# A change to a kernel

A Trainium2 kernel in raw Bass. Each change is traced through the code before it is run; then its result is given, and at the end why.

## The inputs

From the reference program:

~~~python
kernel_name = 'mk_adj_ffn_d2_adj_r2_6a599c'
~~~

The reference program's inputs, by name, type and shape:

~~~text
x: float32 [128, 128, 128]
adj: int32 [128, 128, 128]
L0_gnn_W: float32 [128, 128]
L0_gnn_a_1: float32 [128, 1]
L0_gnn_a_2: float32 [128, 1]
L0_gnn_a_12: float32 [128, 128]
L0_gnn_W_1: float32 [128, 128]
L0_gnn_W_2: float32 [128, 128]
L0_ffn_gate_w: float32 [128, 8]
L0_ffn_gate_b: float32 [8]
L0_ffn_w1: float32 [8, 128, 512]
L0_ffn_b1: float32 [8, 512]
L0_ffn_w2: float32 [8, 512, 128]
L0_ffn_b2: float32 [8, 128]
L1_gnn_W: float32 [128, 128]
L1_gnn_a: float32 [2, 128]
L1_gnn_bias: float32 [128]
L1_ffn_W_gat: float32 [128, 16]
L1_ffn_att_src: float32 [4, 4]
L1_ffn_att_dst: float32 [4, 4]
L1_ffn_b_gat: float32 [16]
L1_ffn_ln_gamma: float32 [16]
L1_ffn_ln_beta: float32 [16]
L1_ffn_W1: float32 [4, 128, 256]
L1_ffn_b1: float32 [4, 256]
L1_ffn_W2: float32 [4, 256, 128]
L1_ffn_b2: float32 [4, 128]
L1_ffn_edge_index: int32 [2, 524288]
~~~

## The kernel

This version passes the check below. Parts that the changes do not touch are left out, as marked.

~~~python
import math
from contextlib import ExitStack
import concourse.bass as bass
from concourse import mybir
ALU = mybir.AluOpType
ACT = mybir.ActivationFunctionType
F32 = mybir.dt.float32
BF16 = mybir.dt.bfloat16
I32 = mybir.dt.int32
U32 = mybir.dt.uint32
AX_X = mybir.AxisListType.X
P = 128
GRAPHS = NODES = FEAT = 128
PER = 4
GROUPS = GRAPHS // PER
WIDE = PER * FEAT
EPS = 1e-5
SLOPE = 0.2
TOKENS = GRAPHS * NODES
EXPERTS = 8
HIDDEN = 512
HC = HIDDEN // P
CAPACITY = (5 * TOKENS + 4 * EXPERTS - 1) // (4 * EXPERTS)
SLOT_GROUPS = CAPACITY // WIDE
EDGES = 524288
COLS = EDGES // P
LOG_COLS = COLS.bit_length() - 1
LOG_EDGES = EDGES.bit_length() - 1
NODE_BIT = TOKENS
LOG_NODES = TOKENS.bit_length() - 1
KEY_INSIDE = 1 << 28
KEY_CLAMPED = 2 << 28
KEY_DROPPED = 3 << 28
FAN = 64
SEARCHES = 2 * NODES
HEADS = 4
TOP_EXPERTS = 4
GAT = HEADS * TOP_EXPERTS
ROW = GAT + HEADS
TAB = ROW + HEADS
WINDOW = 24
PART_TILES = 16
PART = PART_TILES * P
BLOCK = 2 * PART
BLOCKS_MAX = EDGES // BLOCK + 1
UNIT = 4
UNITS = GRAPHS // UNIT
TURNS = 2 * P
ADJ_SLOTS = 4
CLEAR = 640
SLOT = FEAT + 2
NO_TOKEN = 2 * TOKENS
ARENA = 12032
HIDDEN1 = 256
HC1 = HIDDEN1 // P
BIG = 1e30
def ge(engine, semaphore, value):
    if isinstance(value, int) and value <= 0:
        return
    engine.wait_ge(semaphore, value)
def across(ap, n):
    return bass.AP(ap.tensor, 0, [[0, P], [1, n]])
def pipeline(engine, first, step, total=GROUPS, after=0):
    for n in range(first, 4):
        step(n, n % 4)
    with engine.Fori(1, total // 4 - 1) as turn:
        for u in range(4):
            step(turn * 4 + u, u)
    for n in range(total - 4, total + after):
        step(n, n % 4)
def live(n, total=GROUPS):
    return not isinstance(n, int) or 0 <= n < total
def normalise(act, out, x, rstd, shift, g):
    for u in range(PER):
        b = g * PER + u
        last = act.activation(out[:, u, :], x[:, bass.ds(b, 1), :].rearrange("p o f -> p (o f)"), ACT.Identity,
                              bias=shift[:, bass.ds(b, 1)], scale=rstd[:, bass.ds(b, 1)])
    return last
def bn(dve, stats, x, g):
    for v in range(PER):
        q = g * PER + v
        last = dve.bn_stats(stats[:, bass.ds(q, 1), :].rearrange("p o s -> p (o s)"), x[:, bass.ds(q, 1), :].rearrange("p o f -> p (o f)"))
    return last
class Norm:
    def __init__(self, sem, tag, stats, scratch, rstd, shift):
        self.made, self.rooted, self.done = (sem(f"norm_{n}_{tag}") for n in ("step", "root", "done"))
        self.stats, self.scratch, self.rstd, self.shift = stats, scratch, rstd, shift
    def dve_before_root(self, dve):
        s, t = self.scratch, self.stats
        even, odd = t[:, :, 1], t[:, :, 4]
        dve.tensor_tensor(s[:, 0, :], even, odd, ALU.subtract).then_inc(self.made, 1)
        dve.wait_ge(self.made, 1)
        dve.scalar_tensor_tensor(s[:, 1, :], s[:, 0, :], 0.25, s[:, 0, :], ALU.mult, ALU.mult).then_inc(self.made, 1)
        dve.wait_ge(self.made, 2)
        dve.tensor_tensor(s[:, 0, :], t[:, :, 2], t[:, :, 5], ALU.add).then_inc(self.made, 1)
        dve.wait_ge(self.made, 3)
        dve.scalar_tensor_tensor(s[:, 2, :], s[:, 0, :], 1.0 / FEAT, s[:, 1, :], ALU.mult, ALU.add).then_inc(self.made, 1)
        dve.wait_ge(self.made, 4)
        dve.tensor_scalar(s[:, 2, :], s[:, 2, :], EPS, None, ALU.add).then_inc(self.made, 1)
    def act_root(self, act):
        act.wait_ge(self.made, 5)
        act.activation(self.scratch[:, 1, :], self.scratch[:, 2, :], ACT.Sqrt).then_inc(self.rooted, 1)
    def dve_behind_root(self, dve):
        s, t = self.scratch, self.stats
        dve.wait_ge(self.rooted, 1)
        dve.reciprocal(self.rstd[:, :], s[:, 1, :]).then_inc(self.made, 1)
        dve.tensor_tensor(s[:, 0, :], t[:, :, 1], t[:, :, 4], ALU.add).then_inc(self.made, 1)
        dve.wait_ge(self.made, 7)
        dve.scalar_tensor_tensor(self.shift[:, :], s[:, 0, :], -0.5, self.rstd[:, :], ALU.mult, ALU.mult).then_inc(self.done, 1)
class Attention:
    def __init__(self, sem, layer, x, masked, stats, rstd, shift, ident, w, view, small, banks, masked_s, key_made):
        def s(name):
            return sem(f"g{layer}_{name}")
        self.first = layer == 0
        self.x, self.masked, self.stats, self.rstd, self.shift, self.ident, self.w = x, masked, stats, rstd, shift, ident, w
        self.sides = 2 if self.first else 1
        self.feat, self.featT = view(0, 2, PER, FEAT), view(1024, 2, PER, NODES)
# ... lines 118 to 126 left out
        self.normed, self.turned, self.featT_s, self.asked, self.queries_s, self.righted, self.right_s = map(
            s, ("normed", "turned", "featT", "asked", "queries", "righted", "right"))
# ... lines 129 to 133 left out
    def act(self, act):
        pipeline(act, -4, lambda n, u: self.act_step(act, n, u), after=1)
# ... lines 136 to 173 left out
    def pe(self, pe):
        pipeline(pe, -3, lambda n, u: self.pe_step(pe, n, u))
    def pe_step(self, pe, n, u):
# ... lines 177 to 214 left out
            if live(a):
                f = self.featT[:, (u + 3) % 2, :, :]
                pe.wait_ge(self.featT_s, a + 1)
                if self.first:
                    ge(pe, self.queries_s, a)
                    pe.matmul(self.b_queries[:, :, :], w["bilinear"], f, start=True, stop=True).then_inc(self.asked, 1)
                ge(pe, self.right_s, a)
                for v in range(PER):
                    last = pe.matmul(self.b_right[:, v, :, :], f[:, v, :], w["other"], start=True, stop=True)
                last.then_inc(self.righted, 1)
    def dve_held(self, dve, m):
# ... lines 226 to 230 left out
        for v in range(PER):
# ... lines 232 to 234 left out
            else:
                q = self.x[:, m * PER + v, :]
                last = dve.scalar_tensor_tensor(q, self.b_near[:, v, :], self.share[:, v:v + 1], q, ALU.mult, ALU.add)
        last.then_inc(self.held if self.first else self.updated, 1)
    def dve_scores(self, dve, b):
        if not live(b):
            return
        dve.wait_ge(self.low_s, b + 1)
        ge(dve, self.exped, b - 1)
        dve.tensor_tensor(self.score[:, b % 2, :, :], self.b_score[:, :, :], self.low[:, :, :], ALU.max).then_inc(self.score_s, 1)
        dve.wait_ge(self.score_s, b + 1)
        dve.tensor_reduce(self.below[:, b % 2, :], self.score[:, b % 2, :, :], AX_X, ALU.max, negate=True).then_inc(self.below_s, 1)
    def dve_biased(self, dve, a):
        if not live(a):
            return
        dve.wait_ge(self.righted, a + 1)
        ge(dve, self.out_s, a - 3)
        dve.tensor_tensor(self.right[:, a % 4, :, 0, :], self.b_right[:, :, 0, :],
                          self.w["bias"].unsqueeze(1).to_broadcast([P, PER, FEAT]), ALU.add).then_inc(self.right_s, 1)
    def dve_updated(self, dve, m):
        if not live(m):
            return
        mine = self.x[:, m * PER:(m + 1) * PER, :]
        if self.first:
            dve.wait_ge(self.grown_s, m + 1)
            dve.scalar_tensor_tensor(self.out[:, :, :], self.grown[:, :, :], -1.0, self.out[:, :, :], ALU.add, ALU.max).then_inc(self.elu, 1)
            dve.wait_ge(self.elu, m + 1)
            dve.tensor_tensor(mine, mine, self.out[:, :, :], ALU.add).then_inc(self.updated, 1)
        dve.wait_ge(self.updated, m + 1)
        bn(dve, self.stats, self.x, m).then_inc(self.stats_s, 1)
class Projection:
    def __init__(self, sem, tag, x, rstd, shift, ident, weight, cols, into, view, banks, lo=0, turned_in=(0, 1), put_in=(2, 3)):
        self.feat, self.featT = view(lo, 2, PER, FEAT), view(lo + 1024, 2, PER, NODES)
        self.b_featT, self.b_out = ([banks[:, k, :].rearrange("p (v i) -> p v i", v=PER) for k in pair] for pair in (turned_in, put_in))
        self.ahead = len(set(turned_in))
        self.normed, self.turned, self.featT_s, self.projected, self.kept = (
            sem(f"{tag}_{n}") for n in ("normed", "turned", "featT", "projected", "kept"))
        self.x, self.rstd, self.shift, self.ident, self.weight, self.cols, self.into = x, rstd, shift, ident, weight, cols, into
    def act(self, act):
        pipeline(act, -2, lambda n, u: self.act_step(act, n, u))
    def act_step(self, act, n, u):
            a, f = n + 1, n + 2
            if live(a):
                act.wait_ge(self.turned, a + 1)
                ge(act, self.projected, a - 1)
                act.activation(self.featT[:, (u + 1) % 2, :, :], self.b_featT[(u + 1) % 2][:, :, :], ACT.Copy).then_inc(self.featT_s, 1)
            if live(f):
                ge(act, self.turned, f - 1)
                normalise(act, self.feat[:, u % 2, :, :], self.x, self.rstd, self.shift, f).then_inc(self.normed, 1)
    def pe(self, pe):
        pipeline(pe, -1, lambda n, u: self.pe_step(pe, n, u))
    def pe_step(self, pe, n, u):
            a = n + 1
            if live(a):
                pe.wait_ge(self.normed, a + 1)
                ge(pe, self.featT_s, a - self.ahead + 1)
                for v in range(PER):
# ... lines 292 to 299 left out
    def dve(self, dve, n):
        dve.wait_ge(self.projected, n + 1)
        dve.tensor_scalar(self.into[:, n * PER:(n + 1) * PER, :], self.b_out[n % 2][:, :, 0:self.cols], 1.0, None, ALU.mult).then_inc(self.kept, 1)
def front(nc, sem, a, x, stats, scratch, rstd, shift, masked, tab, W, fills, ident, ones, upto, row_id, wanted, counted, found,
          keys_dram, slots_dram, rows_dram, edges_dram, ids_dram, table_dram):
    with ExitStack() as ctx:
        def sb(name, shape, dt=F32):
            return ctx.enter_context(nc.sbuf_tensor(name, shape, dt))
# ... lines 308 to 319 left out
        b1, b2 = sb("b1", [P, 2, HC]), sb("b2", [1, 2, FEAT])
        banks = ctx.enter_context(nc.psum_tensor("banks", [P, 8, 512], F32))
        def view(lo, *shape):
            flat = arena[:, lo:lo + math.prod(shape)]
            names = "abcde"[:len(shape)]
            return flat.rearrange(f"p ({' '.join(names)}) -> p {' '.join(names)}", **dict(zip(names, shape)))
# ... lines 326 to 329 left out
            sem(f"sort_{n}") for n in ("step", "half_ready", "turned", "copied", "sorted", "keys_out", "ids", "ids_out"))
# ... lines 331 to 341 left out
        LAG, CHUNK = 12, GROUPS // 4
# ... lines 343 to 353 left out
        route, exped, ranked, ordered, routed = (sem(f"route_{n}") for n in ("step", "exp", "ranked", "order", "done"))
        sent_feat = view(8944, 2, PER, SLOT)
        sent_normed, sent = sem("sent_normed"), (sem("sent_even"), sem("sent_odd"))
        STEPS = EXPERTS * SLOT_GROUPS
        w1, w2 = view(9984, 2, HIDDEN), view(11008, 2, HC, FEAT)
        RING = 5
        rows = [view(7168 + k * PER * SLOT, PER, SLOT) for k in range(RING)]
        rowsT, hid, res = view(1024, 2, WIDE), view(2048, 2, HC, WIDE), view(6144, 2, PER, FEAT)
        b_rowsT = banks[:, 0, :].rearrange("p (r i) -> p r i", r=PER)
        b_hid, b_res = banks[:, 1:4, :], banks[:, 4:6, :].rearrange("p u (r i) -> p u r i", r=PER)
# ... lines 364 to 371 left out
        BATCH, SEARCH = 8, 8
        def rank_views():
            free = from_to["sorted"][1]
            def part_of(lo, *shape):
                names = "abcd"[:len(shape)]
                return free[:, lo:lo + math.prod(shape)].rearrange(f"p ({' '.join(names)}) -> p {' '.join(names)}", **dict(zip(names, shape)))
            hot_node = free[:, 0:BATCH * P].bitcast(BF16).rearrange("p (u c j) -> p u c j", u=2, c=BATCH)
            hot_graph = free[:, BATCH * P:3 * BATCH * P].bitcast(BF16).rearrange("p (u c j) -> p u c j", u=2, c=BATCH)
            lo = 3 * BATCH * P
            return (hot_node, hot_graph, part_of(lo, 3 * P), part_of(lo + 3 * P, 3 * P).bitcast(I32), part_of(lo + 6 * P, 2, FAN),
                    part_of(lo + 7 * P, 2, FAN).bitcast(I32))
        held, whole, below = (adjacent[:, c, 0:2 * P].bitcast(F32) for c in range(3))
        b_held, b_upto, b_whole = (banks[:, k, 0:2 * P] for k in (0, 1, 2))
        span_s, rank, hot, counted_s, summed, ranked_s = (sem(f"rank_{n}") for n in ("span", "step", "hot", "counted", "summed", "done"))
        flat_adj = adjacent[:, :, :].rearrange("p c f -> p (c f)").bitcast(F32)
        fetched = flat_adj[:, 0:2 * SEARCH * FAN].rearrange("p (u c f) -> p u c f", u=2, c=SEARCH)
        before = flat_adj[:, 2 * SEARCH * FAN:3 * SEARCH * FAN].rearrange("p (c f) -> p c f", c=SEARCH)
        fetched_s, compared, looked = (sem("fetched_even"), sem("fetched_odd")), sem("compared"), sem("looked")
        HALF, LEVELS, BLOCKS = COLS // 2, LOG_EDGES - LOG_COLS, COLS // P
        THERE_AFTER = {1: -1, 2: 4, 3: 10, 4: 17, 5: 24, 6: 31}
        BACK_AFTER = {1: 0, 2: 5, 3: 11, 4: 18, 5: 26, 6: 33}
        FIRST_THERE, FIRST_BACK = 20, 22
        ROW_STEPS = 1 + 2 * ((LOG_COLS - 1) // 2) + 1
        from_to = {}
        block = ctx.enter_context(nc.Block())
        REPEAT = 16
        def clears(table):
            return -(-(math.prod(table.shape) // P) // (CLEAR * REPEAT))
        def clear(sp, table, done):
            flat = table.rearrange("(p r) d -> p (r d)", p=P)
            width = math.gcd(flat.shape[1], CLEAR)
            for c in range(clears(table)):
                part = flat[:, c * CLEAR * REPEAT:min((c + 1) * CLEAR * REPEAT, flat.shape[1])].rearrange("p (r w) -> p r w", w=width)
                sp.dma_start(part, zeros[:, 0:width].unsqueeze(1).to_broadcast(list(part.shape))).then_inc(done, 16)
        @block.vector
        def _(dve):
            steps = [0]
            def step(ins):
                ins.then_inc(made, 1)
                steps[0] += 1
            def join():
                dve.wait_ge(made, steps[0])
            def link(ins):
                step(ins)
                join()
            def both_ways(k, j, a, b):
                c, m, n = 1 << j, 1 << (k - 1 - j), COLS >> (k + 1)
                va = a[:, :].rearrange("p (n d m t c) -> p n d m t c", n=n, d=2, m=m, t=2, c=c)
                vb = b[:, :].rearrange("p (n d m t c) -> p n d m t c", n=n, d=2, m=m, t=2, c=c)
                for d in (0, 1):
                    ops = (ALU.max, ALU.min) if d else (ALU.min, ALU.max)
                    for t in (0, 1):
                        step(dve.tensor_tensor(vb[:, :, d, :, t, :], va[:, :, d, :, 0, :], va[:, :, d, :, 1, :], ops[t]))
                join()
            def upwards(a, b, c):
                va = a.rearrange("p (m t c) -> p m t c", t=2, c=c)
                vb = b.rearrange("p (m t c) -> p m t c", t=2, c=c)
                for t, op in ((0, ALU.min), (1, ALU.max)):
                    step(dve.tensor_tensor(vb[:, :, t, :], va[:, :, 0, :], va[:, :, 1, :], op))
                join()
# ... lines 432 to 478 left out
            def advance(count):
                for _ in range(count):
                    next(sorter, None)
# ... lines 482 to 525 left out
            def link2(ins):
                ins.then_inc(route, 1)
                asked[0] += 1
                dve.wait_ge(route, asked[0])
            def wide(ap):
                return ap.unsqueeze(2).to_broadcast([P, GRAPHS, EXPERTS])
            def each(ap):
                return ap.unsqueeze(1).to_broadcast([P, GRAPHS, EXPERTS])
# ... lines 534 to 538 left out
            L = logits[:, :, :]
# ... lines 540 to 567 left out
            def combine(n):
                dve.wait_ge(came[n % 2], 16 * (n // 2 + 1))
                mine = x[:, n * PER:(n + 1) * PER, :]
                dve.tensor_tensor(mine, mine, got[:, n % 2, :, :], ALU.add).then_inc(added, 1)
                dve.wait_ge(added, n + 1)
                bn(dve, stats, x, n).then_inc(got_stats, 1)
# ... lines 574 to 597 left out
            dve.tensor_copy(held[:, :], b_held).then_inc(rank, 1)
            dve.wait_ge(summed, 2)
            rows_f = found[:, 1, :]
            link(dve.tensor_copy(whole[:, :], b_whole))
# ... lines 602 to 615 left out
            def search():
                n = searched[0]
                searched[0] += 1
                cols = slice(n * SEARCH, (n + 1) * SEARCH)
                dve.wait_ge(fetched_s[n % 2], 16 * SEARCH * (n // 2 + 1))
                dve.tensor_tensor(before[:, :, :], fetched[:, n % 2, :, :],
                                  wanted[:, cols].unsqueeze(2).to_broadcast([P, SEARCH, FAN]), ALU.is_lt).then_inc(compared, 1)
                dve.wait_ge(compared, n + 1)
                dve.tensor_reduce(counts[:, cols], before[:, :, :], AX_X, ALU.add).then_inc(looked, 1)
                dve.wait_ge(looked, n + 1)
            for n in range(-3, GROUPS + 1):
# ... lines 627 to 656 left out
        def _(sp):
            sp.dma_start(ping[:, :].bitcast(I32), a["edges"][0, :].rearrange("(p f) -> p f", p=P)).then_inc(edges_in, 16)
            sp.dma_start(pong[:, :].bitcast(I32), a["edges"][1, :].rearrange("(p f) -> p f", p=P)).then_inc(edges_in, 16)
            sp.dma_start(gat_w[:, 0:GAT], a["gat_w"]).then_inc(gat_in, 16)
            sp.dma_start(att[:, :, :], bass.AP(a["att"].tensor, 0, [[0, P], [1, 2 * GAT]]).rearrange("p (a c) -> p a c", a=2)).then_inc(gat_in, 16)
            sp.dma_start(x[:, :, :], a["x"]).then_inc(x_in, 16)
            sp.dma_start(gate_w[:, :], a["gate_w"]).then_inc(gate_in, 16)
# ... lines 664 to 697 left out
        def _(pe):
            def there_or_back(n):
                pe.wait_ge(half_ready, n + 1)
                for k in range(4):
                    ge(pe, copied, 4 * n + k - 1)
                    for v in range(PER):
                        blk = n % 2 * BLOCKS // 2 + k * PER + v
                        last = pe.transpose(banks[:, 6 + k % 2, v * P:(v + 1) * P], from_to[n][0][:, blk * P:(blk + 1) * P], ident)
                    last.then_inc(turned, 1)
            def turns(level, half):
                for h in (0, 1):
                    there_or_back(4 * level + 2 * half + h)
# ... lines 710 to 714 left out
            for lhs, to in ((upto, incl), (ones, total)):
                for h in (0, 1):
                    cols = slice(h * part_g, (h + 1) * part_g)
                    pe.matmul(to[:, cols, :], lhs[:, :], chosen[:, cols, :], start=True, stop=True).then_inc(ranked, 1)
            turns(0, 0)
            turns(0, 1)
            def turn_rows(m):
                pe.wait_ge(rows_in[m % RING], 16 * (m // RING + 1))
                ge(pe, rowsT_s, m)
                for r in range(PER):
                    last = pe.transpose(b_rowsT[:, r, :], rows[m % RING][:, r, 0:FEAT], ident)
                last.then_inc(rows_turned, 1)
            def hidden(m):
                e = m // SLOT_GROUPS
                pe.wait_ge(w_in[e % 2], 64 * (e // 2 + 1))
                pe.wait_ge(rowsT_s, m + 1)
                for c in range(HC):
                    at = m * HC + c
                    ge(pe, hid_s, at - 2)
                    pe.matmul(b_hid[:, at % 3, :], w1[:, e % 2, c * P:(c + 1) * P], rowsT[:, m % 2, :], start=True, stop=True).then_inc(hid_mm, 1)
            def results(n):
                e = n // SLOT_GROUPS
                pe.wait_ge(hid_s, (n + 1) * HC)
                ge(pe, res_s, n - 1)
                pe.matmul(b_res[:, n % 2, :, :], ones[0:1, :], b2[:, e % 2, :].unsqueeze(1).to_broadcast([1, PER, FEAT]), start=True, stop=False)
                for r in range(PER):
                    for c in range(HC):
                        last = pe.matmul(b_res[:, n % 2, r, :], hid[:, n % 2, c, r * P:(r + 1) * P], w2[:, e % 2, c, :], start=False,
                                         stop=(r == PER - 1 and c == HC - 1))
                last.then_inc(res_mm, 1)
# ... lines 745 to 766 left out
            pe.wait_ge(rank, 1)
            pe.matmul(b_upto, upto[:, :], held[:, :], start=True, stop=True).then_inc(summed, 1)
            pe.matmul(b_whole, ones[:, :], held[:, :], start=True, stop=True).then_inc(summed, 1)
            pe.wait_ge(ranked_s, 1)
            pe.wait_ge(gat_made, 2)
# ... lines 772 to 775 left out
        def _(act):
            def there_or_back(n):
                for k in range(4):
                    at = n % 2 * HALF + k * 512
                    act.wait_ge(turned, 4 * n + k + 1)
                    act.activation(from_to[n][1][:, at:at + 512], banks[:, 6 + k % 2, :], ACT.Copy).then_inc(copied, 1)
            def turns(level, half):
                for h in (0, 1):
                    there_or_back(4 * level + 2 * half + h)
# ... lines 785 to 803 left out
            def copy_rows(m):
                act.wait_ge(rows_turned, m + 1)
                ge(act, hid_mm, (m - 1) * HC)
                act.activation(rowsT[:, m % 2, :], b_rowsT[:, :, :].rearrange("p r i -> p (r i)"), ACT.Copy).then_inc(rowsT_s, 1)
                if m >= 4:
                    act.wait_ge(res_out[m % 2], 16 * PER * ((m - 4) // 2 + 1))
                act.activation(token_of[:, m % 4, :].unsqueeze(2), rows[m % RING][:, :, FEAT:FEAT + 1], ACT.Copy, bias=float(NO_TOKEN), scale=-1.0).then_inc(token_s, 1)
            def grow(n):
                e = n // SLOT_GROUPS
                act.wait_ge(w_in[e % 2], 64 * (e // 2 + 1))
                ge(act, res_mm, n - 1)
                for c in range(HC):
                    at = n * HC + c
                    act.wait_ge(hid_mm, at + 1)
                    act.activation(hid[:, n % 2, c, :], b_hid[:, at % 3, :], ACT.Relu, bias=b1[:, e % 2, c:c + 1]).then_inc(hid_s, 1)
            def result(n):
                act.wait_ge(res_mm, n + 1)
                if n >= 2:
                    act.wait_ge(res_out[n % 2], 16 * PER * (n // 2))
                for r in range(PER):
                    last = act.activation(res[:, n % 2, r, :], b_res[:, n % 2, r, :], ACT.Copy, scale=rows[n % RING][:, r, FEAT + 1:SLOT])
                last.then_inc(res_s, 1)
# ... lines 826 to 848 left out
        def _(pool):
# ... lines 850 to 858 left out
            def load(e):
                h = e % 2
                for to, of in ((w1[:, h, :], a["w1"]), (w2[:, h, :, :], a["w2"]), (b1[:, h, :], a["b1T"])):
                    pool.dma_start(to, of[e]).then_inc(w_in[h], 16)
                pool.dma_start(b2[:, h, :], bass.AP(a["b2"].tensor, e * FEAT, [[0, 1], [1, FEAT]])).then_inc(w_in[h], 16)
            load(0)
            load(1)
            pool.wait_ge(slots_clear, clears(slots_dram) * 16)
            pool.wait_ge(routed, 1)
            for n in range(GROUPS):
                pool.wait_ge(sent_normed, n + 1)
                for v in range(PER):
                    q = n * PER + v
                    pool.indirect_dma_start(slots_dram, bass.IndirectOffsetOnAxis(send[:, q:q + 1], 0), sent_feat[:, n % 2, v, :], None,
                                            bounds_check=EXPERTS * CAPACITY - 1, oob_is_err=False).then_inc(sent[n % 2], 16)
            pool.wait_ge(unwritten, clears(rows_dram) * 16)
            for n in range(STEPS):
                pool.wait_ge(res_s, n + 1)
                pool.wait_ge(token_s, n + 1)
                for r in range(PER):
                    pool.indirect_dma_start(rows_dram, bass.IndirectOffsetOnAxis(token_of[:, n % 4, r:r + 1], 0), res[:, n % 2, r, :], None,
                                            bounds_check=TOKENS - 1, oob_is_err=False).then_inc(res_out[n % 2], 16)
                if (n + 1) % SLOT_GROUPS == 0 and n // SLOT_GROUPS + 2 < EXPERTS:
                    load(n // SLOT_GROUPS + 2)
# ... lines 883 to 886 left out
            for n in range(SEARCHES // SEARCH):
                if n >= 2:
                    pool.wait_ge(looked, n - 1)
                for c in range(SEARCH):
                    q = n * SEARCH + c
                    pool.indirect_dma_start(fetched[:, n % 2, c, :], None, keys_dram,
                                            bass.IndirectOffsetOnAxis(row_ids[:, q:q + 1], 0)).then_inc(fetched_s[n % 2], 16)
def edges_and_experts1(nc, sem, a, x, rstd, shift, node, found, counted, source_ids, row_id, table_dram, edges_dram, out, ident, ones):
    E = TOP_EXPERTS
    SPAN = UNIT * NODES
    ROOT_GUESS = float(0x5F3759DF)
    with ExitStack() as ctx:
        def sb(name, shape, dt=F32):
            return ctx.enter_context(nc.sbuf_tensor(name, shape, dt))
        def ps(name, shape):
            return ctx.enter_context(nc.psum_tensor(name, shape, F32))
# ... lines 903 to 907 left out
        reached, through, plan_f = sb("reached", [P, UNITS]), sb("through", [P, 4]), sb("plan_f", [P, 4])
# ... lines 909 to 916 left out
        sc, hide = sb("win_score", [P, UNIT, WINDOW, HEADS]), sb("win_hide", [P, UNIT, WINDOW])
        newtop, fade = sb("win_top", [P, UNIT, HEADS]), sb("win_fade", [P, UNIT, HEADS])
        msg, got, sums, adv = sb("win_msg", [P, UNIT, WINDOW, GAT]), sb("win_got", [P, UNIT, GAT]), sb("win_sums", [P, UNIT, HEADS]), sb("win_adv", [P, UNIT])
        gat_b, gamma, beta = sb("gat_b", [P, GAT]), sb("gat_gamma", [P, GAT]), sb("gat_beta", [P, GAT])
        whole, agg, square = sb("gat_whole", [P, UNIT, HEADS]), sb("gat_agg", [P, UNIT, GAT]), sb("gat_square", [P, UNIT, GAT])
        mean, var, root, half = (sb(f"gat_{n}", [P, UNIT]) for n in ("mean", "var", "root", "half"))
        s4, one, two, val = (sb(n, [P, UNIT, E]) for n in ("s4", "one", "two", "val"))
        first, second, w_first, w_second = (sb(n, [P, UNIT]) for n in ("first_best", "second_best", "first_w", "second_w"))
        pref_i, pref = sb("pref_i", [P, E], I32), sb("pref", [P, E])
        w1, b1 = sb("x1_w1", [P, E, HIDDEN1]), sb("x1_b1", [P, E * HC1])
        w2, b2 = sb("x1_w2", [P, E * HC1, FEAT]), sb("x1_b2", [P, E, FEAT])
        feat, featT = sb("x1_feat", [P, UNIT, FEAT]), sb("x1_featT", [P, SPAN])
        hid, weighed, y = sb("x1_hid", [P, E * HC1, SPAN]), sb("x1_weighed", [P, E, UNIT, FEAT]), sb("x1_y", [P, UNIT, FEAT])
        b_next, b_featT, b_hid, b_res = ps("b_next", [P, 512]), ps("x1_b_featT", [P, UNIT, P]), ps("x1_b_hid", [P, 2, SPAN]), ps("x1_b_res", [P, E, UNIT, FEAT])
        b_most, b_due, b_plan = b_featT[:, 0, :], b_hid[:, 0, 0:UNITS], b_res[:, 0, :, :]
        consts_in, weights_in, drawn = (sem(f"p_{n}") for n in ("consts_in", "weights_in", "drawn"))
        prepared, shifted, spread, turned_plan, planned, init_exp = (sem(f"p_{n}") for n in (
            "prepared", "shifted", "spread", "turned_plan", "planned", "init_exp"))
        ids_in, rows_in, rows_out = ([sem(f"e_{n}{u}") for u in (0, 1)] for n in ("ids_in", "rows_in", "rows_out"))
        picked, win_in, win_late, win_clear, win_seen, win_free = (sem(f"w_{n}") for n in (
            "picked", "in", "late", "clear", "seen", "free"))
        step_s, scored, exped, gap_s, gap_exped = (sem(f"w_{n}") for n in ("step", "scored", "exped", "gap", "gap_exped"))
        normed, turned, featT_s, hid_mm, hid_s, hid_free, res_mm, res_free, summed, out_done = (sem(f"x1_{n}") for n in (
            "normed", "turned", "featT", "hid_mm", "hid", "hid_free", "res_mm", "res_free", "summed", "out_done"))
        block = ctx.enter_context(nc.Block())
        edges_v = edges_dram.rearrange("(s q c) w -> s q (c w)", c=PART_TILES, q=P)
        ids_v = source_ids.rearrange("r (h q c) -> (r h) q c", c=PART_TILES, q=P)
        def bounds(engine):
            beyond = engine.value_load(loops[0:1, 0:1], min_val=0, max_val=EDGES)
            more = engine.value_load(loops[0:1, 1:2], min_val=1, max_val=BLOCKS_MAX - 1)
            rest = engine.value_load(loops[0:1, 2:3], min_val=1, max_val=UNITS)
            return more, rest, rest + beyond // WINDOW * UNITS
        def planned_unit(engine, n):
            return engine.value_load(plan[0:1, 0, bass.ds(n, 1)], min_val=0, max_val=UNITS - 1)
        def planned_left(engine, n):
            return engine.value_load(plan[0:1, 1, bass.ds(n, 1)], min_val=0, max_val=UNITS)
        def take(engine, semaphore, count):
            engine.wait_ge(semaphore, count)
            engine.sem_inc(semaphore, -count)
        marks = {}
        @block.vector
        def _(dve):
            made = [0]
            def link(ins, mark=None):
                ins.then_inc(prepared, 1)
                made[0] += 1
                dve.wait_ge(prepared, made[0])
                marks[mark] = made[0]
            link(dve.memset(due[:, :], 0.0))
            dve.memset(left[:, GRAPHS:GRAPHS + UNIT], 0.0).then_inc(prepared, 1)
            dve.memset(y[:, :, :], 0.0).then_inc(summed, 1)
            made[0] += 1
            dve.wait_ge(prepared, made[0])
# ... lines 970 to 1015 left out
            def heads(ap):
                return ap.unsqueeze(2).to_broadcast([P, GRAPHS, HEADS])
            S, C = self_w[:, :, :], clamp_w[:, :, :]
# ... lines 1019 to 1043 left out
            FULL = [P, UNIT, WINDOW, HEADS]
# ... lines 1045 to 1048 left out
            A, B = agg[:, :, :], square[:, :, :]
            def per16(ap):
                return ap.unsqueeze(2).to_broadcast([P, UNIT, GAT])
            def each16(ap):
                return ap.unsqueeze(1).to_broadcast([P, UNIT, GAT])
            def per4(ap):
                return ap.unsqueeze(2).to_broadcast([P, UNIT, E])
            def turn(came, unit, theirs, after):
                mine, theirs, after = bass.ds(unit * UNIT, UNIT), bass.ds(theirs * UNIT, UNIT), bass.ds(after * UNIT, UNIT)
                done = [0]
                def step(ins):
                    ins.then_inc(step_s, 1)
                    done[0] += 1
                def settle():
                    dve.wait_ge(step_s, done[0])
                def then(ins):
                    step(ins)
                    settle()
                then(dve.tensor_tensor(feat[:, :, :], x[:, mine, :], rstd[:, mine].unsqueeze(2).to_broadcast([P, UNIT, FEAT]), ALU.mult))
                dve.tensor_tensor(feat[:, :, :], feat[:, :, :], shift[:, mine].unsqueeze(2).to_broadcast([P, UNIT, FEAT]), ALU.add).then_inc(normed, 1)
                came()
                dve.sem_inc(win_seen, 1)
                step(dve.tensor_tensor(sc[:, :, :, :], w[:, :, :, GAT:ROW], node[:, mine, ROW:TAB].unsqueeze(2).to_broadcast(FULL), ALU.add))
                step(dve.tensor_tensor(hide[:, :, :], order[:, :].unsqueeze(1).to_broadcast([P, UNIT, WINDOW]),
                                       left[:, theirs].unsqueeze(2).to_broadcast([P, UNIT, WINDOW]), ALU.is_ge))
                settle()
                step(dve.scalar_tensor_tensor(flat, flat, SLOPE, flat, ALU.mult, ALU.max))
                step(dve.tensor_scalar(left[:, theirs], left[:, theirs], -float(WINDOW), None, ALU.add))
                settle()
                step(dve.scalar_tensor_tensor(sc[:, :, :, :], hide[:, :, :].unsqueeze(3).to_broadcast(FULL), -BIG, sc[:, :, :, :], ALU.mult, ALU.add))
                step(dve.tensor_scalar(adv[:, :], left[:, theirs], 0.0, float(WINDOW), ALU.is_gt, ALU.mult))
                settle()
# ... lines 1081 to 1088 left out
                settle()
                dve.tensor_scalar(top[:, mine, :], newtop[:, :, :], 1.0, None, ALU.mult).then_inc(scored, 1)
                take(dve, exped, 2)
                dve.tensor_tensor(msg[:, :, :, :].rearrange("p t k (h e) -> p (t k) h e", h=HEADS),
# ... lines 1093 to 1137 left out
                    if hot is one:
                        then(dve.scalar_tensor_tensor(s4[:, :, :], one[:, :, :], -BIG, s4[:, :, :], ALU.mult, ALU.add))
                take(dve, gap_exped, 1)
                then(dve.tensor_scalar(w_first[:, :], w_second[:, :], 1.0, None, ALU.add))
                then(dve.reciprocal(w_first[:, :], w_first[:, :]))
                then(dve.tensor_tensor(w_second[:, :], w_second[:, :], w_first[:, :], ALU.mult))
                step(dve.tensor_tensor(one[:, :, :], one[:, :, :], per4(w_first[:, :]), ALU.mult))
                step(dve.tensor_tensor(two[:, :, :], two[:, :, :], per4(w_second[:, :]), ALU.mult))
                settle()
                step(dve.tensor_tensor(one[:, :, :], one[:, :, :], two[:, :, :], ALU.add))
                take(dve, res_mm, 1)
                dve.sem_inc(hid_free, 1)
                step(dve.tensor_tensor(weighed[:, :, :, :], b_res[:, :, :, :], b2[:, :, :].unsqueeze(2).to_broadcast([P, E, UNIT, FEAT]), ALU.add))
                settle()
                dve.sem_inc(res_free, 1)
                then(dve.tensor_tensor(weighed[:, :, :, :], weighed[:, :, :, :],
                                       one[:, :, :].rearrange("p v e -> p e v").unsqueeze(3).to_broadcast([P, E, UNIT, FEAT]), ALU.mult))
                then(dve.tensor_tensor(weighed[:, 0:2, :, :], weighed[:, 0:2, :, :], weighed[:, 2:4, :, :], ALU.add))
                then(dve.tensor_tensor(weighed[:, 0, :, :], weighed[:, 0, :, :], weighed[:, 1, :, :], ALU.add))
                take(dve, out_done, 16)
                dve.tensor_tensor(y[:, :, :], weighed[:, 0, :, :], x[:, mine, :], ALU.add).then_inc(summed, 1)
                take(dve, step_s, done[0])
            dve.sem_inc(win_free, 1)
            more, rest, late = bounds(dve)
            def late_came():
                take(dve, win_clear, 1)
                dve.wait_ge(win_late, 16 * UNIT)
            with dve.Fori(0, more) as t:
                turn(lambda: dve.wait_ge(win_in, (t + 1) * (16 * UNIT)), planned_unit(dve, t + 1), planned_left(dve, t + 1), planned_unit(dve, t + 2))
            with dve.Fori(0, late) as m:
                unit = (m + UNITS - rest) & (UNITS - 1)
                turn(late_came, unit, unit, (m + UNITS + 1 - rest) & (UNITS - 1))
        @block.gpsimd
        def _(pool):
# ... lines 1172 to 1177 left out
            pool.affine_select(out=corner[:, :], in_=column_end[:, :], compare_op=ALU.is_ge, fill=0.0, base=0,
                               pattern=[[0, P]], channel_multiplier=-1).then_inc(drawn, 1)
            pool.iota(unit_i[:, :], [[1, UNITS]], base=0, channel_multiplier=0).then_inc(drawn, 1)
            pool.iota(order_i[:, :], [[1, WINDOW]], base=0, channel_multiplier=0).then_inc(drawn, 1)
            pool.iota(pref_i[:, :], [[-1, E]], base=E, channel_multiplier=0).then_inc(drawn, 1)
            def gather(u):
                take(pool, ids_in[u], 16)
                for c in range(PART_TILES):
                    pool.indirect_dma_start(rows[:, u, c, :], None, table_dram,
                                            bass.IndirectOffsetOnAxis(ids[:, u, c:c + 1], 0)).then_inc(rows_in[u], 16)
            def windows(landed):
                take(pool, picked, 1)
                for v in range(UNIT):
                    pool.indirect_dma_start(win[:, v, :], None, edges_dram,
                                            bass.IndirectOffsetOnAxis(win_ids[:, v:v + 1], 0)).then_inc(landed, 16)
            gather(0)
            gather(1)
# ... lines 1195 to 1213 left out
        def _(sp):
            for u in (0, 1):
                sp.dma_start(ids[:, u, :], ids_v[u]).then_inc(ids_in[u], 16)
            sp.dma_start(last_node[:, :], bass.AP(table_dram.tensor, (TOKENS - 1) * TAB, [[0, P], [1, TAB]])).then_inc(consts_in, 16)
            for to, of in ((gat_b, "gat_b"), (gamma, "gamma"), (beta, "beta")):
                sp.dma_start(to[:, :], across(a[of], GAT)).then_inc(consts_in, 16)
            def pass_on(part, u, turn, windows_read):
                sp.wait_ge(rows_in[u], turn * (16 * PART_TILES))
                sp.dma_start(ids[:, u, :], ids_v[bass.ds(part + 2, 1)].rearrange("o q c -> q (o c)")).then_inc(ids_in[u], 16)
                if windows_read:
                    take(sp, win_seen, 1)
                sp.dma_start(edges_v[bass.ds(part, 1)].rearrange("o q f -> q (o f)"), rows[:, u, :, :].rearrange("p c w -> p (c w)")).then_inc(rows_out[u], 16)
            for u in (0, 1):
                pass_on(u, u, 1, False)
# ... lines 1228 to 1234 left out
        @block.scalar
        def _(act):
            for to, of in ((w1[:, :, :], a["w1b"]), (b1[:, :], a["b1b"]), (w2[:, :, :], a["w2b"]),
                           (b2[:, :, :].rearrange("p e d -> p (e d)"), across(a["b2b"], E * FEAT))):
                act.dma_start(to, of).then_inc(weights_in, 16)
            act.wait_ge(weights_in, 64)
            act.wait_ge(prepared, marks["first_terms"])
            act.activation(self_w[:, :, :], self_w[:, :, :], ACT.Exp).then_inc(init_exp, 1)
            act.activation(clamp_w[:, :, :], clamp_w[:, :, :], ACT.Exp).then_inc(init_exp, 1)
            def send(unit):
                take(act, summed, 1)
                act.dma_start(out[:, bass.ds(unit * UNIT, UNIT), :], y[:, :, :]).then_inc(out_done, 16)
            def turn(before):
                take(act, turned, 1)
                act.activation(featT[:, :], b_featT[:, :, :].rearrange("p v i -> p (v i)"), ACT.Copy).then_inc(featT_s, 1)
                take(act, hid_free, 1)
                for c in range(E * HC1):
                    act.wait_ge(hid_mm, c + 1)
                    act.activation(hid[:, c, :], b_hid[:, c % 2, :], ACT.Gelu, bias=b1[:, c:c + 1]).then_inc(hid_s, 1)
                act.sem_inc(hid_mm, -E * HC1)
                send(before)
                take(act, scored, 1)
                act.activation(sc[:, :, :, :], sc[:, :, :, :], ACT.Exp).then_inc(exped, 1)
                act.activation(fade[:, :, :], fade[:, :, :], ACT.Exp).then_inc(exped, 1)
                take(act, gap_s, 1)
                act.activation(w_second[:, :], w_second[:, :], ACT.Exp).then_inc(gap_exped, 1)
            act.wait_ge(planned, 1)
            more, rest, late = bounds(act)
            with act.Fori(0, more) as t:
                turn(planned_unit(act, t))
            with act.Fori(0, late) as m:
                turn((m + 2 * UNITS - 1 - rest) & (UNITS - 1))
            send(UNITS - 1)
            act.wait_ge(out_done, 16)
        @block.tensor
        def _(pe):
            pe.sem_inc(hid_free, 1)
            pe.sem_inc(res_free, 1)
            pe.wait_ge(drawn, 4)
            pe.matmul(b_next[:, 0:2 * GRAPHS], beside[:, :], found[:, 0, 0:2 * GRAPHS], start=True, stop=False)
            pe.matmul(b_next[:, 0:2 * GRAPHS - 1], corner[:, :], found[:, 0, 1:2 * GRAPHS], start=False, stop=False)
            pe.matmul(b_next[:, 2 * GRAPHS - 1:2 * GRAPHS], column_end[:, :], counted, start=False, stop=True).then_inc(shifted, 1)
            pe.wait_ge(prepared, marks["most"])
            pe.transpose(b_most, most[:, :].to_broadcast([P, P]), ident).then_inc(shifted, 1)
            pe.wait_ge(prepared, marks["due"])
            pe.matmul(b_due, ones[:, :], due[:, :], start=True, stop=True).then_inc(spread, 1)
            pe.wait_ge(prepared, marks["plan"])
            for c in range(4):
# ... lines 1283 to 1285 left out
            def turn():
                take(pe, normed, 1)
                for v in range(UNIT):
                    last = pe.transpose(b_featT[:, v, :], feat[:, v, :], ident)
                last.then_inc(turned, 1)
                take(pe, featT_s, 1)
                for c in range(E * HC1):
                    if c >= 2:
                        pe.wait_ge(hid_s, c - 1)
                    pe.matmul(b_hid[:, c % 2, :], w1[:, c // HC1, c % HC1 * P:(c % HC1 + 1) * P], featT[:, :], start=True, stop=True).then_inc(hid_mm, 1)
                take(pe, res_free, 1)
                take(pe, hid_s, E * HC1)
                for e in range(E):
                    for v in range(UNIT):
                        for c in range(HC1):
                            last = pe.matmul(b_res[:, e, v, :], hid[:, e * HC1 + c, v * P:(v + 1) * P], w2[:, e * HC1 + c, :], start=(c == 0), stop=(c == HC1 - 1))
                last.then_inc(res_mm, 1)
            pe.wait_ge(planned, 1)
            more, rest, late = bounds(pe)
            with pe.Fori(0, more):
                turn()
            with pe.Fori(0, late):
                turn()
def build(nc, a, out):
    keys_dram = nc.dram_tensor("keys", (EDGES // FAN, FAN), F32).ap()
    slots_dram = nc.dram_tensor("slots", (EXPERTS * CAPACITY, SLOT), F32).ap()
    rows_dram = nc.dram_tensor("token_results", (TOKENS, FEAT), F32).ap()
    table_dram = nc.dram_tensor("node_table", (TOKENS, TAB), F32).ap()
    ids_dram = nc.dram_tensor("edge_sources", (P + 4 * PART // COLS, COLS), U32).ap()
    edges_dram = nc.dram_tensor("edge_table", (BLOCKS_MAX * BLOCK, ROW), F32).ap()
    with ExitStack() as top:
        in_use = []
        def sem(name):
            in_use.append(nc.alloc_semaphore(name))
            return in_use[-1]
        def renew_semaphores():
            nc.all_engine_barrier()
            nc.clear_and_free_semaphores(in_use)
            in_use.clear()
            nc.all_engine_barrier()
        def keep(name, shape, dt=F32):
            return top.enter_context(nc.sbuf_tensor(name, shape, dt))
        x = keep("x", [P, GRAPHS, FEAT])
        stats = keep("stats", [P, GRAPHS, 6])
        rstd = keep("rstd", [P, GRAPHS])
        shift = keep("shift", [P, GRAPHS])
        scratch = keep("scratch", [P, 3, P])
        ident = keep("ident", [P, P])
        ones = keep("ones", [P, P])
# ... lines 1335 to 1340 left out
        W = {n: keep(n, [P, k]) for n, k in (("bilinear", P), ("key_col", 1), ("query_row0", P), ("both0", 2 * P),
                                             ("query_row1", P), ("key_row1", P), ("other1", P), ("bias1", P))}
        with ExitStack() as ctx:
            def sb(name, shape, dt=F32):
                return ctx.enter_context(nc.sbuf_tensor(name, shape, dt))
# ... lines 1346 to 1348 left out
            ps = ctx.enter_context(nc.psum_tensor("setup_ps", [P, 2, 512], F32))
# ... lines 1350 to 1352 left out
            def _(sp):
                for to, of in ((w0T, a["gnn0_wT"]), (a12, a["gnn0_a12"]), (cols0, a["gnn0_a"]), (w1, a["gnn1_w"]), (cols1, a["gnn1_aT"]),
                               (W["both0"][:, 0:P], a["gnn0_w2"]), (W["both0"][:, P:2 * P], a["gnn0_w1"]), (W["other1"], a["gnn1_wT"]), (W["bias1"], across(a["gnn1_bias"], P))):
                    sp.dma_start(to[:, :], of).then_inc(loaded, 16)
            @block.gpsimd
            def _(pool):
                pool.memset(ident[:, :], 0.0).then_inc(drawn, 1)
                pool.memset(ones[:, :], 1.0).then_inc(drawn, 1)
                pool.iota(row_id[:, :], [[0, 1]], base=0, channel_multiplier=1).then_inc(drawn, 1)
                for c in (0, 1):
# ... lines 1363 to 1371 left out
            def _(pe):
                pe.wait_ge(loaded, 144)
                pe.matmul(ps[:, 0, 0:P], a12[:, :], w0T[:, :], start=True, stop=True).then_inc(prod, 1)
                pe.matmul(ps[:, 0, 128:130], w0T[:, :], cols0[:, :], start=True, stop=True).then_inc(prod, 1)
                pe.matmul(ps[:, 0, 130:132], w1[:, :], cols1[:, :], start=True, stop=True).then_inc(prod, 1)
                pe.wait_ge(made, 1)
                pe.matmul(ps[:, 1, 0:P], m1[:, :], w0T[:, :], start=True, stop=True).then_inc(prod, 1)
            @block.vector
            def _(dve):
# ... lines 1381 to 1404 left out
_OUTS = [((GRAPHS, NODES, FEAT), "float32")]
def kernel(**inputs):
# ... lines 1407 to 1443 left out
    for name, a in laid.items():
        a = _np.ascontiguousarray(a)
        arrays[f"in_{name}_dram"] = a
        args[name] = nc.dram_tensor(f"in_{name}_dram", a.shape, _mybir.dt.from_np(a.dtype), kind="ExternalInput").ap()
    (shape, dtype), = _OUTS
    out = nc.dram_tensor("out_dram", (NODES, GRAPHS, FEAT), _mybir.dt.from_np(_np.dtype(dtype)), kind="ExternalOutput").ap()
# ... lines 1450 to 1453 left out
~~~

## The check

Each version is built for the chip and then run in the instruction-level simulator with its race detector on. The run must end, and the outputs must be finite and agree with the reference within bounds. A version can fail by a data race, a semaphore race, a deadlock, NaN or inf, wrong values, a read of memory that it has not written, or a refusal by the build. The simulator fills memory that was never written with NaN and refuses most reads of bytes that still belong to an earlier tile. The race detector takes semaphore waits and drains, with what follows from them, as order. Queue order serves between TensorE's matmuls and transposes, except in the row-tile case below; on another engine it does not order a compute instruction's write after an earlier compute instruction's read, whatever the distance. It also counts as data races, when nothing orders them, two engines on one PSUM bank and 32-partition quadrant, reads included; two matmuls from different row tiles of one tiling mode into one bank and quadrant; and two Pool instructions in which different Q7 cores both read or both write the same 16 partitions, the cores being counted from each operand's start partition. A wait on an engine's compute instruction covers its earlier compute instructions. Most reads of SBUF or PSUM bytes last written under another tensor's name are refused, padding included.

## Change 1, to the kernel above

~~~diff
--- before.py
+++ after.py
@@ -926,7 +926,7 @@
         w1, b1 = sb("x1_w1", [P, E, HIDDEN1]), sb("x1_b1", [P, E * HC1])
         w2, b2 = sb("x1_w2", [P, E * HC1, FEAT]), sb("x1_b2", [P, E, FEAT])
         feat, featT = sb("x1_feat", [P, UNIT, FEAT]), sb("x1_featT", [P, SPAN])
-        hid, weighed, y = sb("x1_hid", [P, E * HC1, SPAN]), sb("x1_weighed", [P, E, UNIT, FEAT]), sb("x1_y", [P, UNIT, FEAT])
+        hid, weighed, y = sb("x1_hid", [P, E * HC1, SPAN]), sb("x1_weighed", [P, UNIT, FEAT]), sb("x1_y", [P, UNIT, FEAT])
         b_next, b_featT, b_hid, b_res = ps("b_next", [P, 512]), ps("x1_b_featT", [P, UNIT, P]), ps("x1_b_hid", [P, 2, SPAN]), ps("x1_b_res", [P, E, UNIT, FEAT])
         b_most, b_due, b_plan = b_featT[:, 0, :], b_hid[:, 0, 0:UNITS], b_res[:, 0, :, :]
         consts_in, weights_in, drawn = (sem(f"p_{n}") for n in ("consts_in", "weights_in", "drawn"))
@@ -1064,8 +1064,6 @@
                 def then(ins):
                     step(ins)
                     settle()
-                then(dve.tensor_tensor(feat[:, :, :], x[:, mine, :], rstd[:, mine].unsqueeze(2).to_broadcast([P, UNIT, FEAT]), ALU.mult))
-                dve.tensor_tensor(feat[:, :, :], feat[:, :, :], shift[:, mine].unsqueeze(2).to_broadcast([P, UNIT, FEAT]), ALU.add).then_inc(normed, 1)
                 came()
                 dve.sem_inc(win_seen, 1)
                 step(dve.tensor_tensor(sc[:, :, :, :], w[:, :, :, GAT:ROW], node[:, mine, ROW:TAB].unsqueeze(2).to_broadcast(FULL), ALU.add))
@@ -1147,15 +1145,20 @@
                 step(dve.tensor_tensor(one[:, :, :], one[:, :, :], two[:, :, :], ALU.add))
                 take(dve, res_mm, 1)
                 dve.sem_inc(hid_free, 1)
-                step(dve.tensor_tensor(weighed[:, :, :, :], b_res[:, :, :, :], b2[:, :, :].unsqueeze(2).to_broadcast([P, E, UNIT, FEAT]), ALU.add))
                 settle()
+                for e in range(E):
+                    if e == E - 1:
+                        take(dve, out_done, 16)
+                    for v in range(UNIT):
+                        so_far = x[:, bass.ds(unit * UNIT + v, 1), :].rearrange("p o f -> p (o f)") if e == 0 else weighed[:, v, :]
+                        to = y[:, v, :] if e == E - 1 else weighed[:, v, :]
+                        last = dve.scalar_tensor_tensor(to, b_res[:, e, v, :], one[:, v, e:e + 1], so_far, ALU.mult, ALU.add)
+                        if e < E - 1:
+                            step(last)
+                    if e < E - 1:
+                        settle()
+                last.then_inc(summed, 1)
                 dve.sem_inc(res_free, 1)
-                then(dve.tensor_tensor(weighed[:, :, :, :], weighed[:, :, :, :],
-                                       one[:, :, :].rearrange("p v e -> p e v").unsqueeze(3).to_broadcast([P, E, UNIT, FEAT]), ALU.mult))
-                then(dve.tensor_tensor(weighed[:, 0:2, :, :], weighed[:, 0:2, :, :], weighed[:, 2:4, :, :], ALU.add))
-                then(dve.tensor_tensor(weighed[:, 0, :, :], weighed[:, 0, :, :], weighed[:, 1, :, :], ALU.add))
-                take(dve, out_done, 16)
-                dve.tensor_tensor(y[:, :, :], weighed[:, 0, :, :], x[:, mine, :], ALU.add).then_inc(summed, 1)
                 take(dve, step_s, done[0])
             dve.sem_inc(win_free, 1)
             more, rest, late = bounds(dve)
@@ -1244,7 +1247,12 @@
             def send(unit):
                 take(act, summed, 1)
                 act.dma_start(out[:, bass.ds(unit * UNIT, UNIT), :], y[:, :, :]).then_inc(out_done, 16)
-            def turn(before):
+            def turn(mine, before):
+                for v in range(UNIT):
+                    b = mine * UNIT + v
+                    last = act.activation(feat[:, v, :], x[:, bass.ds(b, 1), :].rearrange("p o f -> p (o f)"), ACT.Identity,
+                                          bias=shift[:, bass.ds(b, 1)], scale=rstd[:, bass.ds(b, 1)])
+                last.then_inc(normed, 1)
                 take(act, turned, 1)
                 act.activation(featT[:, :], b_featT[:, :, :].rearrange("p v i -> p (v i)"), ACT.Copy).then_inc(featT_s, 1)
                 take(act, hid_free, 1)
@@ -1261,9 +1269,9 @@
             act.wait_ge(planned, 1)
             more, rest, late = bounds(act)
             with act.Fori(0, more) as t:
-                turn(planned_unit(act, t))
+                turn(planned_unit(act, t + 1), planned_unit(act, t))
             with act.Fori(0, late) as m:
-                turn((m + 2 * UNITS - 1 - rest) & (UNITS - 1))
+                turn((m + UNITS - rest) & (UNITS - 1), (m + 2 * UNITS - 1 - rest) & (UNITS - 1))
             send(UNITS - 1)
             act.wait_ge(out_done, 16)
         @block.tensor
@@ -1296,9 +1304,11 @@
                 take(pe, res_free, 1)
                 take(pe, hid_s, E * HC1)
                 for e in range(E):
+                    pe.matmul(b_res[:, e, :, :], ones[0:1, :], b2[0:1, e, :].unsqueeze(1).to_broadcast([1, UNIT, FEAT]), start=True, stop=False)
                     for v in range(UNIT):
                         for c in range(HC1):
-                            last = pe.matmul(b_res[:, e, v, :], hid[:, e * HC1 + c, v * P:(v + 1) * P], w2[:, e * HC1 + c, :], start=(c == 0), stop=(c == HC1 - 1))
+                            last = pe.matmul(b_res[:, e, v, :], hid[:, e * HC1 + c, v * P:(v + 1) * P], w2[:, e * HC1 + c, :], start=False,
+                                             stop=(v == UNIT - 1 and c == HC1 - 1))
                 last.then_inc(res_mm, 1)
             pe.wait_ge(planned, 1)
             more, rest, late = bounds(pe)
~~~

### Trace

1. The diff, hunk by hunk.
- `weighed` shrinks from [P, E, UNIT, FEAT] to [P, UNIT, FEAT].
- The DVE `turn` loses the two `feat` instructions and the `normed` increment.
- The combination becomes 16 `scalar_tensor_tensor` over `b_res`, `one`, `x`, `weighed` and `y`. `take(dve, out_done, 16)` moves to e == 3, `summed` sits on the last instruction, and `dve.sem_inc(res_free, 1)` follows it.
- ACT `turn(mine, before)` makes `feat` with four activations and increments `normed`.
- The ACT loops pass the current unit as well.
- PE seeds each `b_res[:, e]` with `ones` times `b2` and uses `start=False` afterwards.

2. Space. `weighed` goes from 4·4·128·4 = 8192 bytes to 2048 per partition, so SBUF use falls. PSUM is unchanged: `b_next` 1 bank, `b_featT` 1, `b_hid` 2, `b_res` 4, total 8.

3. Do the ACT units match the DVE units? DVE uses `planned_unit(dve, t + 1)`, and ACT now has `turn(planned_unit(act, t + 1), planned_unit(act, t))`. In the late loop DVE has `(m + UNITS - rest) & (UNITS - 1)`, and ACT `mine` is the same expression. For rest = 5, m = 0, `mine` is 27 and `before` is 58 & 31 = 26. They agree.

4. `feat` on ACT. Identity with scale `rstd` and bias `shift` gives x·rstd + shift, as before. All operands are SBUF and the scalars are [P, 1]. The printed code writes `x` nowhere in this phase. The next turn's write to `feat` must follow PE's transposes: ACT did `take(act, turned, 1)` in the earlier turn, and `turned` is on the last transpose. PE takes `normed` before it sends `turned`, so the second `normed` increment follows PE's decrement. Closed.

5. `b_featT`: PE transposes for turn k+1 follow ACT's copy of turn k. PE took `featT_s` from that copy. In the first turn `b_featT` also held `b_most`. PE now no longer waits on a DVE instruction of the turn, only on `planned`. The DVE lines that read `b_most` and `b_plan` and raise `planned` are left out; nothing is claimed about them.

6. PE seed. `ones[0:1, :]` is K=1, M=128, and `b2[0:1, e, :]` broadcast over UNIT gives N=512, one bank. The seed with `start=True` sets the bits of all 512 columns on all four quadrants, and the following eight matmuls per e add. By the Trainium skill's PSUM page, a write without the first flag adds where the bit is set, so every column gets b2 plus two products. Only one start per bank occurs. The K=1 and the K=128 operands both start at partition 0, so no second row tile of one tiling mode appears.

7. Has `b2` landed before PE reads it? ACT has `act.wait_ge(weights_in, 64)` ahead of every `hid_s` increment, and PE does `take(pe, hid_s, E * HC1)` before the seed. Closed. `ones` is filled in an earlier phase, and this PE block already uses it in the `b_due` matmul.

8. Arithmetic on DVE. For e=0, `weighed[v]` = b_res[0,v]·one[v,0] + x. For e=1 and 2 it is updated in place. For e=3, `y[v]` = b_res[3,v]·one[v,3] + weighed[v]. This equals the former sum. Each instruction has one PSUM tensor, one SBUF tensor and a [P, 1] fp32 scalar, which is legal.

9. Order inside the turn. `one = one + two` is stepped and `settle()` follows it. e=0, 1 and 2 add four steps each, 12 in all, each e closed by `settle()`. e=3 has no step, so `done[0]` matches the increments and `take(dve, step_s, done[0])` can be met. It does not cover the e=3 instructions, since `step_s` counts only up to e=2.

10. `weighed` and `one` across turns. Turn k's e=3 reads `weighed` and `one`; turn k+1 rewrites them. Is there order? The last e=3 instruction increments `summed`. ACT takes it in `send(before)` of turn k+1 and only then runs the `sc` and `fade` exponentials, which increment `exped`. DVE does `take(dve, exped, 2)` before the combination. The accumulation rewriting `weighed` is therefore ordered. Some lines around `one` are left out, though its known later writes also stand behind that take.

11. `y` and `out_done`. The memset raises `summed` once, and the first send in ACT's turn 0 stores and gives 16. DVE takes 16 at e=3, before the four writes. In turn 1 ACT takes `summed` from the v=3 instruction, which covers v=0..2. The final `send(UNITS - 1)` has its increment. No deadlock arises, because `send` precedes `take(act, scored, 1)` as before.

12. `b_res` across turns. In the old code the only `b_res` reader was a step, followed by `settle()`, then `dve.sem_inc(res_free, 1)`. Now the readers of bank e=3 are the four instructions of the last pass, followed by `last.then_inc(summed, 1)` and directly by `dve.sem_inc(res_free, 1)`. Does anything on DVE wait for them first? The last wait is `take(dve, out_done, 16)`, which stands before them, and the last settle covers e=2. The increment stands alone and is not attached to an engine instruction. The Trainium skill's PSUM page says that the sequencer only waits for earlier instructions to be dispatched, so such an increment is no completion signal.

13. Is PE held back by another path? Take turn 0 then turn 1. PE needs `normed`, raised by ACT at the start of its turn 1, after `gap_exped`; that precedes DVE's combination. PE then needs `featT_s` and the `hid_s` increments. ACT's hidden activations need `hid_free`, which DVE raises right after `take(dve, res_mm, 1)`, before the 16 instructions. ACT's `take(act, summed, 1)` comes only in `send(before)`, after all eight `hid_s` increments. So none of PE's waits on ACT carries `summed` of turn 0. PE then has `take(pe, res_free, 1)`, met by the unfenced increment, and writes banks 0, 1, 2 and 3 of `b_res`.

14. Banks 0 to 2 are safe through the settles. For bank 3, DVE reads `b_res[:, 3, v, :]` in turn 0, and PE's seed `pe.matmul(b_res[:, e, :, :], ones[0:1, :], ...)` with e=3 writes it in turn 1. The only link is the bare increment of step 12. On a clock the seed of bank 3 may come well after the read, but no wait establishes that. This holds on every pair of consecutive turns, all four quadrants.

15. `hid_free` is still sound: `res_mm` on PE's last matmul covers its reads of `hid`. Removing the DVE head of the turn drops one early wait. The first stepped writes there touch `sc`, `hide` and `left`, none of which the unfenced e=3 instructions use.

16. Weighing. Values, shapes, counts and unit numbers agree, and no cycle of waits appears. The one fault is the release of `res_free` ahead of completion of the last DVE reads of `b_res` bank 3, set against PE's next-turn write. A race report is the expected first failure. The remaining doubt is whether the detector treats the stand-alone increment as covering earlier DVE work.

Verdict before the run: it fails with a data race (chance of passing: 23 in 100).

### Result

The version failed with a data race.

~~~text
PsumBankConflict: PSUM bank conflict (core 0): PE WRITE(x1_b_res) and the earlier DVE READ(x1_b_res) both use PSUM bank 7, partitions 0-31, and nothing orders them: the earlier instruction is DVE instruction #2273 and engine PE is only synchronized with DVE instructions through #2269.
Prior Instruction I-13565 : DVE TensorScalarPtr out=[dt.float32@x1_y_set+384:[[512, 128], [1, 128]]] in=[dt.float32@x1_b_res_set+1920:[[2048, 128], [1, 128]], dt.float32@one_set+15:[[16, 128], [1, 1]], dt.float32@x1_weighed_set+384:[[512, 128], [1, 128]]] op0=AluOpType.mult reverse0=False op1=AluOpType.add reverse1=False apply_transpose=False is_tensor_scalar_addr=False is_scalar_tensor_tensor=True is_tensor_tensor_scan=False negate_second_output=False  update:S[x1_summed]++1
Current Instruction I-14606 :  PE Matmult out=[dt.float32@x1_b_res_set+1536:[[2048, 128], [1, 512]]] in=[dt.float32@x1_b2_set+384:[[512, 1], [0, 4], [1, 128]], dt.float32@ones_set:[[128, 1], [1, 128]]] start_tensor_calc=True stop_tensor_calc=False tile_size=(32, 128) tile_position=(0, 0) 
~~~

## Trying a fix

Steps 12 and 14 found it: DVE #2273 is the v=3 read of `x1_b_res` at e=3 (offset 1920), I-14606 is PE's next seed of bank 7, and #2269 precedes the four e=3 instructions. A completion wait must stand between those reads and `dve.sem_inc(res_free, 1)`.

~~~diff
--- before.py
+++ after.py
@@ -1154,9 +1154,7 @@
                         to = y[:, v, :] if e == E - 1 else weighed[:, v, :]
                         last = dve.scalar_tensor_tensor(to, b_res[:, e, v, :], one[:, v, e:e + 1], so_far, ALU.mult, ALU.add)
-                        if e < E - 1:
-                            step(last)
-                    if e < E - 1:
-                        settle()
-                last.then_inc(summed, 1)
+                        step(last)
+                    settle()
+                dve.sem_inc(summed, 1)
                 dve.sem_inc(res_free, 1)
                 take(dve, step_s, done[0])
~~~

All 16 combining instructions now count on `step_s`, and the settle after e=3 precedes both stand-alone increments, so `res_free` covers bank 3 and `summed` covers `y`. `done[0]` gains four, matched by four increments, so the closing take is met. `summed` still rises once per turn, after ACT's previous take. No space changes. The remaining risk is a hidden fault around left-out lines, such as the first transposes or ACT's reads of `rstd` and `shift`. Chance of passing: 88 in 100.

The patched version passed the check.

The run confirms that settling the four e = 3 instructions before both `sem_inc` calls removes the race, and no second fault shows; the patched version was not run on a chip. It is a cure: the order is real and the change stays whole. DVE can no longer enter its next `turn` before the e = 3 instructions have completed. A wait is not the only remedy: `res_free` attached to the last e = 3 instruction would also signal completion, but that was not run.

## Why change 1 failed

The deciding rule stands on the Trainium skill's PSUM page: an increment on a sequencer instruction other than a drain, with no wait or drain between it and the earlier work, is no completion signal, because earlier work is only dispatched. Before the change, `settle()` stood between the one `b_res` reader and `dve.sem_inc(res_free, 1)`. A chip has the same hazard, and the page says colliding reads mostly get wrong data. PE must first fill banks 4 to 6, so whether the two meet in time there was not run.

The trace in hindsight. The prediction was right. Steps 12 to 14 decided it: the bare `res_free` increment, the missing path through `summed`, and bank e = 3 as the exposed one. The stated doubt, whether the detector lets a stand-alone increment cover earlier DVE work, is settled: it does not without a wait or an explicit drain. The patched version supports steps 6 to 9 on the seed, the arithmetic and the order in the simulator, with `step_s` now counting 16 steps from the loop instead of 12. Steps 5 and 10 touched left-out lines, about `planned` and about the writes of `one`, and said so.

To carry over. When the last reads of a buffer are split off or moved, check that a wait on their completion or an explicit drain still stands before any stand-alone `sem_inc` that frees the buffer, or that the freeing increment is attached to the last of them; an increment attached for another consumer does not by itself order the one that frees it.
